# A change to a kernel

A Trainium2 kernel in raw Bass. Each change is traced through the code before it is run; then its result is given, and at the end why.

## The inputs

From the reference program:

~~~python
kernel_name = 'mk_perceiver_d1_seqx_r4_036f2e'
~~~

The reference program's inputs, by name, type and shape:

~~~text
x: float32 [1, 128, 512]
ctx_2048: float32 [1, 12544, 512]
mask_BxSxS2_ff0: float32 [1, 128, 12544]
L0_xattn_wq: float32 [512, 512]
L0_xattn_bq: float32 [512]
L0_xattn_wk: float32 [512, 512]
L0_xattn_bk: float32 [512]
L0_xattn_wv: float32 [512, 512]
L0_xattn_bv: float32 [512]
L0_xattn_wo: float32 [512, 512]
L0_xattn_bo: float32 [512]
L0_attn_Wq: float32 [512, 256]
L0_attn_Wk: float32 [512, 256]
L0_attn_Wkg1: float32 [512, 16]
L0_attn_Wkg2: float32 [16, 256]
L0_attn_bkg2: float32 [256]
L0_attn_Wv: float32 [512, 512]
L0_attn_Wg: float32 [512, 512]
L0_attn_bg: float32 [512]
L0_attn_Wo: float32 [512, 512]
L0_ffn_gate_w: float32 [16, 512]
L0_ffn_wg: float32 [16, 512, 256]
L0_ffn_wu: float32 [16, 512, 256]
L0_ffn_wd: float32 [16, 256, 512]
~~~

## The kernel

This version passes the check below. Parts that the changes do not touch are left out, as marked.

~~~python
from contextlib import ExitStack
import concourse.bass as bass
from concourse import mybir
ALU = mybir.AluOpType
ACT = mybir.ActivationFunctionType
AX = mybir.AxisListType
F32 = mybir.dt.float32
F32R = mybir.dt.float32r
BF16 = mybir.dt.bfloat16
U32 = mybir.dt.uint32
P = 128
T = 128
C = 512
CC = C // P
L = 12544
H = 16
D = C // H
G = 4
HG = H // G
KB = 512
KB0 = 256
NB = (L - KB0) // KB + 1
NT = KB // P
LOOP_PERIODS = (NB - 3) // 2
SLOTS = 8
GH = 8
GK = C // 2 // GH
GV = C // GH
GKT = C // 2 // P
E = 16
I = 256
EPS_LN = 1e-5
EPS_Q = 1e-8
QMAX = 127.0
ROUND = 12582912.0
BIG = 3.0e38
EXPERT_SLOTS = 11
CHUNKS_IN = ((), (0, 1), (2,), (3,))
def block_tiles(s):
    return KB0 // P if isinstance(s, int) and s == 0 else NT
def tiles_before(s):
    return 0 if isinstance(s, int) and s == 0 else NT * s - (NT - KB0 // P)
def perceiver_kernel(nc, x, ctx_first, ctx_rest, mask, wq, bq, wkT, bk, wvT, bv, wo, bo,
                     g_wq, g_wk, g_wkg1, g_wkg2, g_bkg2, g_wv, g_wg, g_bg, g_wo,
                     gateT, wg, wu, wd, eye, upper, expert_ids, out):
    ctx = ExitStack()
    with ctx:
        def sb(name, shape, dt=F32, where=ctx):
            return where.enter_context(nc.sbuf_tensor(name, shape, dt))
        def sem(name):
            return ctx.enter_context(nc.semaphore(name))
# ... lines 52 to 77 left out
        drop = sb("drop", [P, H], F32, att)
# ... lines 79 to 130 left out
        bank = {n: ctx.enter_context(nc.psum_tensor(f"bank_{n}", [P, 512], F32)) for n in names}
# ... lines 132 to 164 left out
        masked = sem("masked")
        drop_ready = sem("drop_ready")
# ... lines 167 to 170 left out
        group_applied = sem("group_applied")
        rescale_ready = sem("rescale_ready")
        rescale_turned = sem("rescale_turned")
        scaled = sem("scaled")
# ... lines 175 to 204 left out
        STACKED = 12 * 16
        def par(p, ph):
            return p, ph
        def keys_bank(s, g):
            if isinstance(s, int) and s == 0:
                return bank[("k", "v", "o", "a")[g]][:, 0:KB0]
            return bank["k"][:, :]
        block = ctx.enter_context(nc.Block())
        @block.sync
        def _(sp):
            def load_ctx(at, parity):
                if at is None:
                    sp.dma_start(raw[0][:, :, 0:KB0], ctx_first).then_inc(ctx_landed[0], 16)
                else:
                    sp.dma_start(raw[parity][:, :, :], ctx_rest[at]).then_inc(ctx_landed[parity], 16)
            def load_mask(at, parity):
                if isinstance(at, int) and at == 0:
                    sp.dma_start(mask_sb[0][:, 0:KB0], mask[:, 0:KB0]).then_inc(mask_landed[0], 16)
                else:
                    sp.dma_start(mask_sb[parity][:, :], mask[:, bass.ds(at, KB)])\
                      .then_inc(mask_landed[parity], 16)
            def stack_keys(g, width, made):
                sp.wait_ge(k_hi_ready, made)
                sp.wait_ge(k_lo_ready, made)
                for j in range(HG):
                    for r, part in enumerate((k_hi, k_lo, k_hi)):
                        sp.dma_start(k_stack[r * D:(r + 1) * D, HG * g + j, 0:width].bitcast(F32),
                                     part[g % 2][j * D:(j + 1) * D, 0:width].bitcast(F32))\
                          .then_inc(k_landed[g], 16)
            def period(p, half, parity, load=True, project=True):
                value = sp.snap if not isinstance(p, int) else int
                split_before = value(CC * (p + 1))
                block_at = value(p + 1)
# ... lines 238 to 240 left out
                if load:
                    sp.wait_ge(ctx_lo_ready, split_before)
                    sp.wait_ge(ctx_hi_ready, split_before)
                    load_ctx(block_at, parity)
                for q in range(G):
                    if project:
                        stack_keys(q, KB, keys_made[q])
                    if q == 3 and project and not (isinstance(p, int) and p + 2 >= NB):
                        sp.wait_ge(masked, masks_before)
                        load_mask(mask_at, parity)
            sp.dma_start(x_sb[:, :], x).then_inc(x_landed, 16)
            load_ctx(None, 0)
# ... lines 253 to 283 left out
            def load_expert(e):
                at = experts_at[e % EXPERT_SLOTS]
                for n, w in enumerate((wg, wu, wd)):
                    sp.dma_start(at[:, n, :].rearrange("p (c i) -> p c i", c=4 if n < 2 else 2),
                                 w[e].rearrange("(c p) i -> p c i", p=P))\
                      .then_inc(expert_landed[e % EXPERT_SLOTS], 16)
            for e in range(4):
                load_expert(e)
            sp.wait_ge(folded, NB)
            sp.wait_ge(kept_even, tiles_before(NB) * G // 2)
            for where, what in ((w_kg1[:, :, :], g_wkg1), (w_kg2[:, :], g_wkg2),
                                (bkg2_b[:, :], g_bkg2.partition_broadcast(P)),
                                (bg_b[:, :], g_bg.partition_broadcast(P)), (upper_sb[:, :], upper),
                                (gate_sb[:, :, :], gateT), (ids_sb[:, :], expert_ids.partition_broadcast(P))):
                sp.dma_start(where, what).then_inc(tail_landed, 16)
            for e in range(4, EXPERT_SLOTS):
                load_expert(e)
            for e in range(EXPERT_SLOTS, E):
                sp.wait_ge(down_done, e - EXPERT_SLOTS + 1)
                load_expert(e)
            sp.wait_ge(out_ready, 1)
            sp.dma_start(out, t0[:, :]).then_inc(out_landed, 16)
            sp.wait_ge(out_landed, 16)
        @block.tensor
        def _(pe):
            def project_keys(s, g, part):
                width = KB0 if isinstance(s, int) and s == 0 else KB
                slot = project_slot[0]
                if part == 0:
                    if g == 0:
                        pe.wait_ge(ctx_hi_ready, CC * (s + 1))
                        pe.wait_ge(ctx_lo_ready, CC * (s + 1))
                    if not (isinstance(s, int) and s == 0):
                        pe.wait_ge(k_lo_ready, G * s + g)
                steps = [(c, a, b) for c in range(CC)
                         for a, b in ((wk_hi, c_hi[slot]), (wk_hi, c_lo[slot]), (wk_lo, c_hi[slot]))]
                for n in range(part * 6, part * 6 + 6):
                    c, a, b = steps[n]
                    mm = nc.tensor.matmul(keys_bank(s, g), a[:, c, g * P:(g + 1) * P],
                                          b[:, c, 0:width], start=(n == 0), stop=(n == 11))
                if part == 1:
                    mm.then_inc(k_projected, 1)
            def project_values(s, t, part):
                slot = project_slot[0]
                if part == 0 and not (isinstance(s, int) and s == 0 and t == 0):
                    pe.wait_ge(v_ready, tiles_before(s) + t)
                steps = [(c, a, b) for c in range(CC)
                         for a, b in ((c_hi[slot], wv_hi), (c_hi[slot], wv_lo), (c_lo[slot], wv_hi))]
                for n in range(part * 6, part * 6 + 6):
                    c, a, b = steps[n]
                    mm = nc.tensor.matmul(bank["v"][:, :], a[:, c, t * P:(t + 1) * P], b[:, c, :],
                                          start=(n == 0), stop=(n == 11))
                if part == 1:
                    mm.then_inc(v_projected, 1)
            def score_pair(s, g, j):
                width = KB0 if isinstance(s, int) and s == 0 else KB
                n = H * s + HG * g + j
                if not (isinstance(n, int) and n == 0):
                    pe.wait_ge(masked, n)
                if j == 0:
                    pe.wait_ge(k_landed[g], STACKED * (s + 1))
                for h in (j, j + 1):
                    nc.tensor.matmul(ps_s[h % 2][:, 0:width], q_stack[:, HG * g + h, :],
                                     k_stack[:, HG * g + h, 0:width], start=True, stop=True).then_inc(scored, 1)
            def turn(s, g, t):
                n = tiles_before(s) * G + g * block_tiles(s) + t
                if t == 0:
                    pe.wait_ge(prob_ready, H * s + HG * (g + 1))
                if not (isinstance(s, int) and s == 0 and g == 0 and t < 2):
                    pe.wait_ge(kept_even if t % 2 == 0 else kept_odd, (n - t % 2) // 2 if isinstance(n, int) else tiles_before(s) * (G // 2) + (g * block_tiles(s) + t - t % 2) // 2)
                for j in range(HG):
                    tr = nc.tensor.transpose(ps_t[t % 2][:, j * T:(j + 1) * T],
                                             prob[:, (HG * g + j) % SLOTS, t * P:(t + 1) * P], ident[:, :])
                tr.then_inc(turned, 1)
            def apply(s, g, t, slot):
                n = tiles_before(s) * (G // 2) + (g * block_tiles(s) + t - t % 2) // 2
                pe.wait_ge(kept_even if t % 2 == 0 else kept_odd, n + 1)
                if t == 0 and g == 0:
                    pe.wait_ge(v_ready, tiles_before(s) + block_tiles(s))
                    if not (isinstance(s, int) and s == 0):
                        pe.wait_ge(folded, s)
                for j in range(HG):
                    h = HG * g + j
                    mm = nc.tensor.matmul(bank["o"][j * D:(j + 1) * D, g * T:(g + 1) * T],
                                          v_sb[slot][:, t, h * D:(h + 1) * D], probT[:, t, j * T:(j + 1) * T],
                                          start=(t == 0), stop=(t == block_tiles(s) - 1),
                                          tile_position=(0, j * D))
                if t == block_tiles(s) - 1:
                    mm.then_inc(group_applied, 1)
            def period(p, parity, project=True):
                project_slot[0] = (parity + 1) % 2
                nt = block_tiles(p)
                for q in range(G):
                    s, g = (p, q + 1) if q < 3 else (p + 1, 0)
                    if q < 3 or project:
                        score_pair(s, g, 0)
                    if project:
                        project_keys(p + 1, q, 0)
                        project_keys(p + 1, q, 1)
                    if q < 3 or project:
                        score_pair(s, g, 2)
                    turn(p, q, 0)
                    turn(p, q, 1)
                    if project:
                        project_values(p + 1, q, 0)
                    apply(p, q, 0, parity)
                    apply(p, q, 1, parity)
                    if nt > 2:
                        turn(p, q, 2)
                        turn(p, q, 3)
                    if project:
                        project_values(p + 1, q, 1)
                    if nt > 2:
                        apply(p, q, 2, parity)
                        apply(p, q, 3, parity)
                pe.wait_ge(rescale_ready, p + 1)
                for g in range(G):
                    tr = nc.tensor.transpose(bank["a"][:, g * T:(g + 1) * T],
                                             rescale_w[:, HG * g:HG * (g + 1), :].rearrange("p h d -> p (h d)"),
                                             ident[:, :])
                tr.then_inc(rescale_turned, 1)
            project_slot = [0]
            pe.wait_ge(w_hi_ready, 2 * CC)
            pe.wait_ge(w_lo_ready, 2 * CC)
            for g in range(G):
                project_keys(0, g, 0)
                project_keys(0, g, 1)
            pe.wait_ge(ident_ready, 1)
            pe.wait_ge(quant_ready, 1)
            xqT_ps = bank["t0"][:, :].bitcast(BF16)
            for c in range(CC):
                nc.tensor.transpose(xqT_ps[:, c * T:(c + 1) * T], xq[:, c * P:(c + 1) * P], ident_bf[:, :])
            nc.tensor.transpose(bank["t1"][:, 0:T], x_scale_w[:, :], ident[:, :]).then_inc(quant_turned, 1)
            def turn_weight():
                for c in range(CC):
                    view = ps_s[c // 2][:, :].bitcast(BF16)
                    for k in range(CC):
                        at = (c % 2) * C + k * P
                        tr = nc.tensor.transpose(view[:, at:at + P], w_q[:, k, c * P:(c + 1) * P], ident_bf[:, :])
                tr.then_inc(quant_turned, 1)
            pe.wait_ge(quant_ready, 2)
            turn_weight()
            pe.wait_ge(turned_kept, 2)
            for g in range(G):
                for c in range(CC):
                    mm = nc.tensor.matmul(bank["t0"][:, g * T:(g + 1) * T], wqT[:, c, g * P:(g + 1) * P],
                                          xqT[:, c, :], start=(c == 0), stop=(c == CC - 1))
            mm.then_inc(q_made, 1)
            pe.wait_ge(k_lo_ready, G)
            for t in range(KB0 // P):
                project_values(0, t, 0)
                project_values(0, t, 1)
            pe.wait_ge(quant_ready, 3)
            turn_weight()
            for k in range(CC):
                tr = nc.tensor.transpose(bank["o"][:, k * P:(k + 1) * P], wo_scale_w[:, k, :], ident[:, :])
            tr.then_inc(quant_turned, 1)
            pe.wait_ge(turned_kept, 4)
            pe.wait_ge(q_landed, STACKED)
            score_pair(0, 0, 0)
            score_pair(0, 0, 2)
            period(0, 0)
            with pe.Fori(0, LOOP_PERIODS) as i:
                period(2 * i + 1, 1)
                period(2 * i + 2, 0)
            period(NB - 2, (NB - 2) % 2)
            period(NB - 1, (NB - 1) % 2, project=False)
            pe.wait_ge(folded, NB)
            for g in range(G):
                tr = nc.tensor.transpose(bank["t0"][:, g * P:(g + 1) * P], acc[:, g, :], ident[:, :])
            tr.then_inc(pe_done, 1)
            pe.wait_ge(dve_done, 1)
            view = bank["t1"][:, :].bitcast(BF16)
            for c in range(CC):
                tr = nc.tensor.transpose(view[:, c * T:(c + 1) * T], o_q[:, c * P:(c + 1) * P], ident_bf[:, :])
            tr.then_inc(pe_done, 1)
            pe.wait_ge(dve_done, 2)
            for c in range(CC):
                mm = nc.tensor.matmul(bank["s0"][:, :], o_qT[:, c, :], woT[:, c, :], start=(c == 0), stop=(c == CC - 1))
            mm.then_inc(pe_done, 1)
            def turn_x(src, b):
                for c in range(CC):
                    tr = nc.tensor.transpose(bank[b][:, c * T:(c + 1) * T], src[:, c * P:(c + 1) * P], ident[:, :])
                tr.then_inc(pe_done, 1)
            pe.wait_ge(dve_done, 3)
            turn_x(t1, "t0")
            pe.wait_ge(dve_done, 4)
            pe.wait_ge(gla_landed, 16 * 5)
            pe.wait_ge(tail_landed, 16 * 7)
            for c in range(CC):
                mm = nc.tensor.matmul(bank["s0"][0:16, 0:T], w_kg1[:, c, :], xT[:, c, :], start=(c == 0), stop=(c == CC - 1))
            mm.then_inc(pe_done, 1)
            for n, w in enumerate((w_gq, w_gk)):
                for m in range(GKT):
                    for c in range(CC):
                        mm = nc.tensor.matmul(bank["k" if n == 0 else "v"][:, m * T:(m + 1) * T],
                                              w[:, c, m * P:(m + 1) * P], xT[:, c, :], start=(c == 0), stop=(c == CC - 1))
            mm.then_inc(pe_done, 1)
            pe.wait_ge(act_done, 2)
# ... lines 483 to 510 left out
            turn_x(t0, "v")
            pe.wait_ge(dve_done, 9)
            for c in range(CC):
                mm = nc.tensor.matmul(bank["o"][:, :], xT[:, c, :], w_go[:, c, :], start=(c == 0), stop=(c == CC - 1))
            mm.then_inc(pe_done, 1)
            pe.wait_ge(dve_done, 10)
            turn_x(t1, "t0")
            pe.wait_ge(dve_done, 11)
            for c in range(CC):
                mm = nc.tensor.matmul(bank["t1"][:, 0:E], xT[:, c, :], gate_sb[:, c, :], start=(c == 0), stop=(c == CC - 1))
            mm.then_inc(pe_done, 1)
            nc.tensor.matmul(bank["a"][:, :], ident[:, :], x_sb[:, :], start=True, stop=False)
            def up(e):
                at = experts_at[e % EXPERT_SLOTS]
                pe.wait_ge(expert_landed[e % EXPERT_SLOTS], 48 * (e // EXPERT_SLOTS + 1))
                if e >= 2:
                    pe.wait_ge(act_ready, e - 1)
                b = ps_s[e % 2]
                for n in range(2):
                    w = at[:, n, :].rearrange("p (c i) -> p c i", c=CC)
                    for c in range(CC):
                        mm = nc.tensor.matmul(b[:, n * I:(n + 1) * I], xT[:, c, :], w[:, c, :],
                                              start=(c == 0), stop=(c == CC - 1))
                mm.then_inc(up_done, 1)
            def turn_act(e):
                pe.wait_ge(act_ready, e + 1)
                b = bank["k" if e % 2 == 0 else "v"]
                if e >= 2:
                    pe.wait_ge(act_kept, e - 1)
                for n in range(I // P):
                    tr = nc.tensor.transpose(b[:, n * T:(n + 1) * T], act_e[e % 2][:, n * P:(n + 1) * P], ident[:, :])
                tr.then_inc(act_turned, 1)
            def down(e):
                pe.wait_ge(act_kept, e + 1)
                w = experts_at[e % EXPERT_SLOTS][:, 2, :].rearrange("p (c i) -> p c i", c=I // P)
                for n in range(I // P):
                    mm = nc.tensor.matmul(bank["a"][:, :], act_eT[e % 2][:, n, :], w[:, n, :],
                                          start=False, stop=(e == E - 1 and n == I // P - 1))
                mm.then_inc(down_done, 1)
            for e in range(E + 2):
                if e < E:
                    up(e)
                if e >= 2:
                    down(e - 2)
                if 1 <= e <= E:
                    turn_act(e - 1)
        @block.scalar
        def _(act):
            def split(s, half, slot, c):
                width = KB0 if isinstance(s, int) and s == 0 else KB
                nc.scalar.activation(c_hi[slot][:, c, 0:width], raw[slot][:, c, 0:width], ACT.Copy)\
                  .then_inc(ctx_hi_ready, 1)
            def keys_hi(s, g):
                width = KB0 if isinstance(s, int) and s == 0 else KB
                act.wait_ge(k_projected, G * s + g + 1)
                if g >= 2 or not (isinstance(s, int) and s == 0):
                    act.wait_ge(k_landed[(g - 2) % 4], STACKED * (s + 1) if g >= 2 else STACKED * s)
                nc.scalar.activation(k_hi[g % 2][:, 0:width], keys_bank(s, g), ACT.Identity,
                                     bias=bk_c[:, g:g + 1]).then_inc(k_hi_ready, 1)
            def exponentials(s, g, j, slot):
                width = KB0 if isinstance(s, int) and s == 0 else KB
                h = HG * g + j
                act.wait_ge(masked, H * s + h + 1)
                at = prob[:, h % SLOTS, 0:width]
                nc.scalar.activation(at, at, ACT.Exp, bias=neg_max[slot][:, h:h + 1], scale=-1.0,
                                     accum_out=row_sum[slot][:, h:h + 1]).then_inc(prob_ready, 1)
            def keep(s, g, t):
                n = tiles_before(s) * G + g * block_tiles(s) + t
                act.wait_ge(turned, n + 1)
                nc.scalar.activation(probT[:, t, :], ps_t[0][:, :], ACT.Copy).then_inc(kept_even, 1)
            def period(p, half, parity, project=True, split_next=True):
                nt = block_tiles(p)
                for q in range(G):
                    s, g = (p, q + 1) if q < 3 else (p + 1, 0)
                    slot = parity if q < 3 else (parity + 1) % 2
                    scores = q < 3 or project
                    if split_next:
                        if q == 1:
                            act.wait_ge(k_projected, G * (p + 1))
                            act.wait_ge(v_projected, tiles_before(p) + nt)
                            act.wait_ge(ctx_landed[parity], 16 * (half + 2))
                        for c in CHUNKS_IN[q]:
                            split(p + 2, None, parity, c)
                    if q == 3:
                        if not (isinstance(p, int) and p == 0):
                            act.wait_ge(folded, p)
                        act.wait_ge(drop_ready, (H // 2) * (p + 1))
                        nc.scalar.activation(rescale_w[:, :, :], drop[:, :].unsqueeze(2).to_broadcast([P, H, D]),
                                             ACT.Exp).then_inc(rescale_ready, 1)
                    if scores:
                        exponentials(s, g, 0, slot)
                        exponentials(s, g, 1, slot)
                    if project:
                        keys_hi(p + 1, q)
                    if scores:
                        exponentials(s, g, 2, slot)
                        exponentials(s, g, 3, slot)
                    keep(p, q, 0)
                    if nt > 2:
                        keep(p, q, 2)
            act.wait_ge(ctx_landed[0], 16)
            for c in range(CC):
                split(0, 0, 0, c)
            act.wait_ge(wk_landed, 16)
            for c in range(CC):
                nc.scalar.activation(wk_hi[:, c, :], wk_nat[:, c, :], ACT.Copy).then_inc(w_hi_ready, 1)
            act.wait_ge(wv_landed, 16)
            for c in range(CC):
                nc.scalar.activation(wv_hi[:, c, :], wv_nat[:, c, :], ACT.Copy).then_inc(w_hi_ready, 1)
            act.wait_ge(dve_chain, 3)
            nc.scalar.activation(col[:, 3:4], col[:, 2:3], ACT.Sqrt).then_inc(act_done, 1)
            act.wait_ge(bias_landed, 16 * 4)
            for g in range(G):
                keys_hi(0, g)
            act.wait_ge(q_ready, 1)
            nc.scalar.activation(q_hi[:, :, :], q_sb[:, :, :], ACT.Copy).then_inc(q_hi_ready, 1)
            act.wait_ge(w_lo_ready, 2 * CC)
            act.wait_ge(ctx_landed[1], 16)
            for c in range(CC):
                split(1, 0, 1, c)
            for j in range(HG):
                exponentials(0, 0, j, 0)
            period(0, 0, 0)
            with act.Fori(0, LOOP_PERIODS) as i:
                period(2 * i + 1, i, 1)
                period(2 * i + 2, i + 1, 0)
            period(NB - 2, (NB - 2) // 2, (NB - 2) % 2, split_next=False)
            period(NB - 1, (NB - 1) // 2, (NB - 1) % 2, project=False, split_next=False)
            def std(n):
                act.wait_ge(dve_done, n)
            act.wait_ge(var_ready, 1)
            nc.scalar.activation(col[:, 3:4], col[:, 2:3], ACT.Sqrt).then_inc(std_ready, 1)
            act.wait_ge(pe_done, 5)
            nc.scalar.activation(t2[0:16, 0:T], bank["s0"][0:16, 0:T], ACT.Copy).then_inc(act_done, 1)
            act.wait_ge(abs_ready, 1)
            nc.scalar.activation(t3[:, 0:C // 2], t3[:, 0:C // 2], ACT.Exp, scale=-1.0).then_inc(exp_neg, 1)
            act.wait_ge(exp_neg, 1)
            nc.scalar.activation(t3[:, 0:C // 2], t3[:, 0:C // 2], ACT.Ln, bias=one_c).then_inc(ln_ready, 1)
            act.wait_ge(pe_done, 10)
            nc.scalar.activation(t1[:, 0:C // 2], bank["t1"][:, 0:C // 2], ACT.Exp).then_inc(decay_ready, 1)
            nc.scalar.activation(t1[:, C // 2:C], bank["t1"][:, 0:C // 2], ACT.Exp, scale=-1.0).then_inc(decay_ready, 1)
            act.wait_ge(gate_ready, 1)
            nc.scalar.activation(t3[:, :], t3[:, :], ACT.Silu).then_inc(silu_ready, 1)
            act.wait_ge(var_ready, 2)
            nc.scalar.activation(small[:, 1, 0:GH], small[:, 0, 0:GH], ACT.Sqrt).then_inc(std_ready, 1)
            act.wait_ge(var_ready, 3)
            nc.scalar.activation(col[:, 3:4], col[:, 2:3], ACT.Sqrt).then_inc(std_ready, 1)
            act.wait_ge(logit_ready, 1)
            nc.scalar.activation(small[:, 2, :], small[:, 0, :], ACT.Exp, bias=col[:, 10:11],
                                 accum_out=col[:, 11:12]).then_inc(route_ready, 1)
            for e in range(E):
                act.wait_ge(up_done, e + 1)
                if e >= 2:
                    act.wait_ge(act_ready, e - 1)
                nc.scalar.activation(silu_e[e % 2][:, :], ps_s[e % 2][:, 0:I], ACT.Silu).then_inc(silu_done, 1)
        @block.gpsimd
        def _(pool):
            def split(s, slot, c):
                width = KB0 if isinstance(s, int) and s == 0 else KB
                pool.wait_ge(ctx_hi_ready, CC * s + c + 1)
                nc.gpsimd.tensor_tensor(c_lo[slot][:, c, 0:width], raw[slot][:, c, 0:width],
                                        c_hi[slot][:, c, 0:width].bitcast(F32), ALU.subtract)\
                  .then_inc(ctx_lo_ready, 1)
            def period(p, half, parity):
                for q in range(G):
                    for c in CHUNKS_IN[q]:
                        split(p + 2, parity, c)
            for c in range(CC):
                split(0, 0, c)
            for n, (hi, lo, src) in enumerate(((wk_hi, wk_lo, wk_nat), (wv_hi, wv_lo, wv_nat))):
                for c in range(CC):
                    pool.wait_ge(w_hi_ready, CC * n + c + 1)
                    nc.gpsimd.tensor_tensor(lo[:, c, :], src[:, c, :], hi[:, c, :].bitcast(F32),
                                            ALU.subtract).then_inc(w_lo_ready, 1)
            for c in range(CC):
                split(1, 1, c)
            period(0, 0, 0)
            with pool.Fori(0, LOOP_PERIODS) as i:
                period(2 * i + 1, i, 1)
                period(2 * i + 2, i + 1, 0)
            pool.wait_ge(scores_kept, 4)
            nc.gpsimd.affine_select(out=at_sb[:, :, :], in_=at_sb[:, :, :], compare_op=ALU.is_ge, fill=0.0,
                                    base=0, pattern=[[0, GH], [1, T]], channel_multiplier=-1).then_inc(pool_done, 1)
        @block.vector
        def _(dve):
            chained = [0]
            def link(ins):
                chained[0] += 1
                ins.then_inc(dve_chain, 1)
                dve.wait_ge(dve_chain, chained[0])
            def variance(src):
                link(nc.vector.bn_stats(stats[:, :], src))
                link(nc.vector.bn_aggr(col[:, 0:2], stats[:, :]))
                return nc.vector.tensor_scalar(col[:, 2:3], col[:, 1:2], EPS_LN, None, ALU.add)
            def normalise(dst, src):
                link(nc.vector.reciprocal(col[:, 4:5], col[:, 3:4]))
                return nc.vector.tensor_scalar(dst, src, col[:, 0:1], col[:, 4:5], ALU.subtract, ALU.mult)
            def scales(scale, inverse, src, n):
                link(nc.vector.tensor_reduce(scale, src, AX.X, ALU.max, apply_absolute_value=True))
                link(nc.vector.tensor_scalar(scale, scale, 1.0 / QMAX, EPS_Q, ALU.mult, ALU.max))
                link(nc.vector.reciprocal(inverse, scale))
            def rounded(dst, tmp):
                link(nc.vector.tensor_scalar(tmp, tmp, -ROUND, QMAX, ALU.add, ALU.min))
                return nc.vector.tensor_scalar(dst, tmp, -QMAX, None, ALU.max)
            def weight(scale, inverse):
                scales(scale, inverse, w_nat[:, :, :], CC)
                for k in range(CC):
                    ins = nc.vector.tensor_scalar(w_rnd[:, k, :], w_nat[:, k, :], inverse[:, k:k + 1], ROUND,
                                                  ALU.mult, ALU.add)
                link(ins)
                return rounded(w_q[:, :, :], w_rnd[:, :, :])
            def keys_lo(s, g):
                width = KB0 if isinstance(s, int) and s == 0 else KB
                dve.wait_ge(k_hi_ready, G * s + g + 1)
                if g >= 2 or not (isinstance(s, int) and s == 0):
                    dve.wait_ge(k_landed[(g - 2) % 4], STACKED * (s + 1) if g >= 2 else STACKED * s)
                nc.vector.scalar_tensor_tensor(out=k_lo[g % 2][:, 0:width], in0=keys_bank(s, g),
                                               scalar=bk_c[:, g:g + 1], in1=k_hi[g % 2][:, 0:width].bitcast(F32),
                                               op0=ALU.add, op1=ALU.subtract).then_inc(k_lo_ready, 1)
            def values(s, t, slot):
                dve.wait_ge(v_projected, tiles_before(s) + t + 1)
                nc.vector.tensor_tensor(v_sb[slot][:, t, :], bank["v"][:, :], bv_b[:, :], ALU.add)\
                  .then_inc(v_ready, 1)
            def mask_pair(s, g, j, slot, half):
                width = KB0 if isinstance(s, int) and s == 0 else KB
                n = H * s + HG * g + j
                if j == 0 and g == 0:
                    dve.wait_ge(mask_landed[slot], 16 * (half + 1))
                if isinstance(s, int) and s == 0 and g < 2:
                    pass
                else:
                    if j == 0:
                        gn = tiles_before(s) * G + g * block_tiles(s) if not (isinstance(s, int) and s == 0) else 0
                        if isinstance(s, int) and s == 0:
                            dve.wait_ge(turned, (g - 1) * (KB0 // P))
                        elif g == 0:
                            dve.wait_ge(turned, turned_before(s, g))
                        else:
                            dve.wait_ge(turned, turned_before(s, g))
                dve.wait_ge(scored, n + 2)
                if not (isinstance(n, int) and n == 0):
                    dve.wait_ge(masked, n)
                    ph = (HG * g + j - 2) % H
                    now, old = (slot, 1 - slot) if (g, j) != (0, 0) else (1 - slot, slot)
                    nc.vector.tensor_tensor(drop[:, ph:ph + 2], neg_max[now][:, ph:ph + 2],
                                            neg_max[old][:, ph:ph + 2], ALU.subtract).then_inc(drop_ready, 1)
                for h in (HG * g + j, HG * g + j + 1):
                    nc.vector.tensor_tensor_reduce(out=prob[:, h % SLOTS, 0:width], in0=ps_s[h % 2][:, 0:width],
                                                   in1=mask_sb[slot][:, 0:width], scale=-1.0,
                                                   scalar=neg_max[1 - slot][:, h:h + 1], op0=ALU.add, op1=ALU.min,
                                                   accum_out=neg_max[slot][:, h:h + 1]).then_inc(masked, 1)
            def turned_before(s, g):
                if g >= 2:
                    return tiles_before(s) * G + (g - 1) * NT
                if isinstance(s, int) and s == 1:
                    return (G + g - 1) * (KB0 // P)
                return tiles_before(s) * G - (1 - g) * NT
            def keep(s, g, t):
                n = tiles_before(s) * G + g * block_tiles(s) + t
                dve.wait_ge(turned, n + 1)
                nc.vector.tensor_copy(probT[:, t, :], ps_t[1][:, :]).then_inc(kept_odd, 1)
            def fold(s, slot):
                dve.wait_ge(group_applied, G * (s + 1))
                dve.wait_ge(prob_ready, H * (s + 1))
                flat = acc[:, :, :].rearrange("p g t -> p (g t)")
                dve.wait_ge(rescale_turned, s + 1)
                nc.vector.tensor_tensor(l_sum[:, :], l_sum[:, :], rescale_w[:, :, 0], ALU.mult).then_inc(scaled, 1)
                nc.vector.tensor_tensor(flat, flat, bank["a"][:, :], ALU.mult).then_inc(scaled, 1)
                dve.wait_ge(scaled, 2 * s + 2)
                nc.vector.tensor_tensor(l_sum[:, :], l_sum[:, :], row_sum[slot][:, :], ALU.add)
                nc.vector.tensor_tensor(flat, flat, bank["o"][:, :], ALU.add).then_inc(folded, 1)
            def period(p, half, parity, project=True):
                nt = block_tiles(p)
                for q in range(G):
                    s, g = (p, q + 1) if q < 3 else (p + 1, 0)
                    slot = parity if q < 3 else 1 - parity
                    mhalf = half if q < 3 else (half if parity == 0 else half + 1)
                    scores = q < 3 or project
                    if scores:
                        mask_pair(s, g, 0, slot, mhalf)
                    elif q == 3:
                        last_drop()
                    if q == 0 and not (isinstance(p, int) and p == 0):
                        fold(p - 1, 1 - parity)
                    if project:
                        keys_lo(p + 1, q)
                    if scores:
                        mask_pair(s, g, 2, slot, mhalf)
                    keep(p, q, 1)
                    if nt > 2:
                        keep(p, q, 3)
                    if project:
                        values(p + 1, q, 1 - parity)
            def last_drop():
                s = NB - 1
                dve.wait_ge(masked, H * NB)
                nc.vector.tensor_tensor(drop[:, H - 2:H], neg_max[s % 2][:, H - 2:H], neg_max[1 - s % 2][:, H - 2:H],
                                        ALU.subtract).then_inc(drop_ready, 1)
            dve.wait_ge(x_landed, 16)
            link(variance(x_sb[:, :]))
            nc.vector.memset(neg_max[1][:, :], BIG).then_inc(init_ready, 1)
            nc.vector.memset(l_sum[:, :], 0.0).then_inc(init_ready, 1)
            nc.vector.memset(acc[:, :, :], 0.0).then_inc(init_ready, 1)
            dve.wait_ge(act_done, 1)
            link(normalise(x_norm[:, :], x_sb[:, :]))
            scales(col[:, 5:6], col[:, 6:7], x_norm[:, :], 1)
            link(nc.vector.tensor_scalar(x_norm[:, :], x_norm[:, :], col[:, 6:7], ROUND, ALU.mult, ALU.add))
            link(rounded(xq[:, :], x_norm[:, :]))
            dve.wait_ge(const_landed, 16)
            nc.vector.tensor_copy(x_scale_w[:, :], col[:, 5:6].to_broadcast([P, P])).then_inc(quant_ready, 1)
            nc.vector.tensor_copy(ident_bf[:, :], ident[:, :]).then_inc(ident_ready, 1)
            dve.wait_ge(wq_landed, 16)
            link(weight(col[:, 12:16], col[:, 16:20]))
            nc.vector.memset(col[:, 8:9], 1.0).then_inc(quant_ready, 1)
            dve.wait_ge(quant_turned, 1)
            nc.vector.tensor_copy(xqT[:, :, :].rearrange("p c t -> p (c t)"),
                                  bank["t0"][:, :].bitcast(BF16)[:, 0:C]).then_inc(turned_kept, 1)
            nc.vector.tensor_copy(x_scale_b, bank["t1"][:, 0:T])
            def keep_weight(dst):
                nc.vector.tensor_copy(dst[:, 0:2, :].rearrange("p c o -> p (c o)"), ps_s[0][:, :].bitcast(BF16))
                return nc.vector.tensor_copy(dst[:, 2:4, :].rearrange("p c o -> p (c o)"), ps_s[1][:, :].bitcast(BF16))
            dve.wait_ge(quant_turned, 2)
            keep_weight(wqT).then_inc(turned_kept, 1)
            nc.vector.memset(col[:, 9:10], 0.0).then_inc(wo_free, 1)
            dve.wait_ge(bias_landed, 16 * 4)
            dve.wait_ge(q_made, 1)
            for g in range(G):
                ins = nc.vector.scalar_tensor_tensor(out=q_sb[:, g, :], in0=bank["t0"][:, g * T:(g + 1) * T],
                                                     scalar=col[:, 12 + g:13 + g], in1=x_scale_b, op0=ALU.mult, op1=ALU.mult)
            link(ins)
            for g in range(G):
                ins = nc.vector.tensor_scalar(q_sb[:, g, :], q_sb[:, g, :], bq_c[:, g:g + 1], float(D) ** -0.5,
                                              ALU.add, ALU.mult)
            ins.then_inc(q_ready, 1)
            for g in range(G):
                keys_lo(0, g)
            dve.wait_ge(q_hi_ready, 1)
            nc.vector.tensor_tensor(q_lo[:, :, :], q_sb[:, :, :], q_hi[:, :, :].bitcast(F32), ALU.subtract)\
              .then_inc(q_lo_ready, 1)
            for t in range(KB0 // P):
                values(0, t, 0)
            dve.wait_ge(wo_landed, 16)
            link(weight(col[:, 12:16], col[:, 16:20]))
            for k in range(CC):
                ins = nc.vector.tensor_copy(wo_scale_w[:, k, :], col[:, 12 + k:13 + k].to_broadcast([P, P]))
            ins.then_inc(quant_ready, 1)
            dve.wait_ge(quant_turned, 4)
            keep_weight(woT).then_inc(turned_kept, 1)
            nc.vector.tensor_copy(wo_scale_b[:, :], bank["o"][:, :]).then_inc(turned_kept, 1)
            mask_pair(0, 0, 0, 0, 0)
            mask_pair(0, 0, 2, 0, 0)
            period(0, 0, 0)
            with dve.Fori(0, LOOP_PERIODS) as i:
                period(2 * i + 1, i, 1)
                period(2 * i + 2, i + 1, 0)
            period(NB - 2, (NB - 2) // 2, (NB - 2) % 2)
            period(NB - 1, (NB - 1) // 2, (NB - 1) % 2, project=False)
            fold(NB - 1, (NB - 1) % 2)
            dve.wait_ge(folded, NB)
            link(nc.vector.reciprocal(col[:, 24:24 + H], l_sum[:, :]))
            dve.wait_ge(pe_done, 1)
            link(nc.vector.tensor_tensor(t0[:, :].rearrange("p (h d) -> p h d", h=H),
                                         bank["t0"][:, :].rearrange("p (h d) -> p h d", h=H),
                                         col[:, 24:24 + H].unsqueeze(2).to_broadcast([P, H, D]), ALU.mult))
            scales(col[:, 5:6], col[:, 6:7], t0[:, :], 1)
            link(nc.vector.tensor_scalar(t0[:, :], t0[:, :], col[:, 6:7], ROUND, ALU.mult, ALU.add))
            rounded(o_q[:, :], t0[:, :]).then_inc(dve_done, 1)
            dve.wait_ge(pe_done, 2)
            nc.vector.tensor_copy(o_qT[:, :, :].rearrange("p c t -> p (c t)"),
                                  bank["t1"][:, :].bitcast(BF16)[:, 0:C]).then_inc(dve_done, 1)
            dve.wait_ge(pe_done, 3)
            link(nc.vector.scalar_tensor_tensor(out=t0[:, :], in0=bank["s0"][:, :], scalar=col[:, 5:6],
                                                in1=wo_scale_b[:, :], op0=ALU.mult, op1=ALU.mult))
            link(nc.vector.tensor_tensor(t0[:, :], t0[:, :], bo_b[:, :], ALU.add))
            link(nc.vector.tensor_tensor(x_sb[:, :], x_sb[:, :], t0[:, :], ALU.add))
            variance(x_sb[:, :]).then_inc(var_ready, 1)
            nc.vector.memset(one_c, 1.0)
            dve.wait_ge(std_ready, 1)
            normalise(t1[:, :], x_sb[:, :]).then_inc(dve_done, 1)
            dve.wait_ge(pe_done, 4)
            nc.vector.tensor_copy(xT[:, :, :].rearrange("p c t -> p (c t)"), bank["t0"][:, :]).then_inc(dve_done, 1)
            dve.wait_ge(pe_done, 7)
            dve.wait_ge(tail_landed, 16 * 7)
            HC = C // 2
# ... lines 895 to 956 left out
            def keep_act(e):
                dve.wait_ge(act_turned, e + 1)
                if e >= 2:
                    dve.wait_ge(down_done, e - 1)
                nc.vector.tensor_copy(act_eT[e % 2][:, :, :].rearrange("p c t -> p (c t)"),
                                      bank["k" if e % 2 == 0 else "v"][:, 0:I]).then_inc(act_kept, 1)
# ... lines 963 to 974 left out
def kernel(**inputs):
# ... lines 976 to 1014 left out
    aps = {k: nc.dram_tensor(f"in_{k}", v.shape, _mybir.dt.from_np(v.dtype), kind="ExternalInput").ap()
           for k, v in arrays.items()}
    out = nc.dram_tensor("out_y", (T, C), _mybir.dt.float32, kind="ExternalOutput").ap()
# ... lines 1018 to 1021 left out
~~~

## The check

Each version is built for the chip and then run in the instruction-level simulator with its race detector on. The run must end, and the outputs must be finite and agree with the reference within bounds. A version can fail by a data race, a semaphore race, a deadlock, NaN or inf, wrong values, a read of memory that it has not written, or a refusal by the build. The simulator fills memory that was never written with NaN and refuses most reads of bytes that still belong to an earlier tile.

## Change 1, to the kernel above

~~~diff
--- before.py
+++ after.py
@@ -379,15 +379,16 @@
                         score_pair(s, g, 0)
                     if project:
                         project_keys(p + 1, q, 0)
+                    turn(p, q, 0)
+                    turn(p, q, 1)
+                    if project:
                         project_keys(p + 1, q, 1)
                     if q < 3 or project:
                         score_pair(s, g, 2)
-                    turn(p, q, 0)
-                    turn(p, q, 1)
+                    apply(p, q, 0, parity)
+                    apply(p, q, 1, parity)
                     if project:
                         project_values(p + 1, q, 0)
-                    apply(p, q, 0, parity)
-                    apply(p, q, 1, parity)
                     if nt > 2:
                         turn(p, q, 2)
                         turn(p, q, 3)
@@ -600,12 +601,12 @@
                     if scores:
                         exponentials(s, g, 0, slot)
                         exponentials(s, g, 1, slot)
+                    keep(p, q, 0)
                     if project:
                         keys_hi(p + 1, q)
                     if scores:
                         exponentials(s, g, 2, slot)
                         exponentials(s, g, 3, slot)
-                    keep(p, q, 0)
                     if nt > 2:
                         keep(p, q, 2)
             act.wait_ge(ctx_landed[0], 16)
@@ -792,11 +793,11 @@
                         last_drop()
                     if q == 0 and not (isinstance(p, int) and p == 0):
                         fold(p - 1, 1 - parity)
+                    keep(p, q, 1)
+                    if scores:
+                        mask_pair(s, g, 2, slot, mhalf)
                     if project:
                         keys_lo(p + 1, q)
-                    if scores:
-                        mask_pair(s, g, 2, slot, mhalf)
-                    keep(p, q, 1)
                     if nt > 2:
                         keep(p, q, 3)
                     if project:
~~~

### Trace

1. The hunks.
   - PE `period`: `turn(p, q, 0)` and `turn(p, q, 1)` move between the halves of `project_keys`, and applies 0 and 1 move before `project_values(p + 1, q, 0)`. This touches banks k, t0/t1, s0/s1, o and v, and `prob_ready`, `kept_*`, `k_projected`, `turned`.
   - ACT `period`: `keep(p, q, 0)` moves before `keys_hi`. This touches ps_t[0], probT, `kept_even`, `k_hi_ready`.
   - DVE `period`: the order becomes `keep(p, q, 1)`, `mask_pair(..., 2, ...)`, `keys_lo`. This touches ps_t[1], probT, drop, neg_max, prob, `masked`, `drop_ready`, `k_lo_ready`.

2. Is there a cycle of waits? Take p=1, q=1.
   - PE scores pair 0 of group 2, and DVE masks it. PE's turn 0 waits `prob_ready` >= 16+8=24, met by stage 0's exponentials.
   - ACT keep 0 and DVE keep 1 need only those turns. PE then runs the second key half, raising `k_projected`, and the second score pair, which waits on `masked` from pair 0.
   - DVE masks pair 2. ACT's `keys_hi` needs `k_projected`; DVE's `keys_lo` needs `k_hi_ready`. ACT's exponentials 2 and 3 need the mask that DVE issues before `keys_lo`.
   - Applies need keeps already issued. At q=0, `folded` comes from the fold that DVE issues before keep 1. No cycle appears.

3. Do the interleaved PE writes disturb an open group? `project_keys` accumulates in bank k for p+1 >= 1, since `keys_bank` returns another bank only for s == 0. The turns write ps_t, and the scores write ps_s. The Trainium skill's PSUM page clears bits only in the written bank, so the open k group keeps its sums.

4. Is probT overwritten before an apply reads it? Keep 0 waits `turned` >= n+1 from a transpose behind the previous stage's applies on PE. The Trainium skill's TensorE page says matmuls complete in program order. That closes it. Tiles 1 to 3 have the same chain.

5. Which order did `keys_lo` carry for the second mask pair? In `mask_pair`, apart from the first pair, DVE writes `drop[:, ph:ph + 2]`. At q=3 the pair belongs to (p+1, 0), so j=2 gives ph = 0 and writes `drop[:, 0:2]`. ACT at q=3 reads all of `drop[:, :]` into `rescale_w`, after `act.wait_ge(drop_ready, (H // 2) * (p + 1))`. That wait orders the read after the block's earlier writes; the next write to columns 0:2 needs a reverse edge.

6. Trace p=0, q=3. `mask_pair(1, 0, 0)` has n=16 and ph=14; it completes the eighth drop and releases ACT. Formerly DVE next ran `keys_lo(1, 3)`, waiting `k_hi_ready` >= 8. ACT raises that in `keys_hi(1, 3)`, behind the rescale read in its strict FIFO. So `dve.wait_ge(k_hi_ready, G * s + g + 1)` stood between read and overwrite. Now it comes after the overwrite.

7. Does another wait replace it?
   - `keep(0, 3, 1)` waits `turned` >= 8. Turn 0 of that stage waits `prob_ready` >= 16 and `kept_even` >= 3, both finished by ACT in stage 2, before the rescale. Turn 1 uses `kept_odd`, which is DVE's own.
   - `mask_pair(1, 0, 2)` has n=18. It waits `scored` >= 20 and `masked` >= 18; the `turned` wait is only for j == 0.
   - The score pair behind that needs `masked` >= 18, and PE's preceding keys need `k_lo_ready` >= 7, whose ACT half is stage 2.
   - PE waits on `rescale_ready` only at the end of the period, and its stage-3 apply waiting on `kept_even` follows `score_pair(1, 0, 2)`.
   
   Nothing reaching this write requires an ACT instruction at or after the rescale. ACT's read and DVE's write of drop columns 0:1 are unordered.

8. Does it recur? A middle trip p=5 has n=98 for the second pair of (6, 0), writing columns 0:2 while ACT's rescale for block 5 may still read. There ACT also waits `folded` >= 5, which is no reverse edge. At p=24 (NB=25) there is no next score pair; the last such stage is p=23.

9. Other uses of the lost order: prob slots of the second pair were released by the j=0 `turned` wait. ps_s reuse is held by `masked`. Bank k reuse by PE still waits for `k_lo_ready`, whose DVE reader itself follows the ACT read. These close. Parts of the sync engine's `period` are left out; they are unchanged and do not sit between this DVE write and ACT's read.

10. Weighing: the order of waits allows progress, so a hang is unlikely. The missing edge is first met at p=0, q=3, and is absent on every schedule even if ACT usually reads early enough to keep values right. The forecast is a data race on `drop`.

Verdict before the run: it fails with a data race (chance of passing: 4 in 100).

### Result

The version failed with a data race.

~~~text
RaceCondition: Single-core race (core 0)
WRITE(drop) without proper synchronization with prior op READ(drop) which is Activation instruction #49, but this WRITE is only synchronized with Activation instructions through #47.
Prior Instruction I-2571 : ACT Activation wait:S[drop_ready]>=8 out=[dt.float32@rescale_w_set:[[512, 128], [1, 512]]] in=[dt.float32@drop_set:[[16, 128], [1, 16], [0, 32]], 0, 1, 0] func=ActivationFunctionType.Exp  update:S[rescale_ready]++1
Current Instruction I-3338 : DVE TensorTensor wait:S[masked]>=18 out=[dt.float32@drop_set:[[16, 128], [1, 2]]] in=[dt.float32@neg_max1_set:[[16, 128], [1, 2]], dt.float32@neg_max0_set:[[16, 128], [1, 2]]] op=AluOpType.subtract  update:S[drop_ready]++1
~~~

## Trying a fix

Steps 5 to 7 found this: I-2571 is ACT's block-0 rescale read of `drop`, and I-3338 is `mask_pair(1, 0, 2)` writing columns 0:2 at n=18; DVE had seen ACT only through #47, the read being #49. A wait on `rescale_ready` supplies the reverse edge.

~~~diff
--- before.py
+++ after.py
@@ -749,4 +749,6 @@
                         else:
                             dve.wait_ge(turned, turned_before(s, g))
+                if g == 0 and j == 2 and not (isinstance(s, int) and s == 0):
+                    dve.wait_ge(rescale_ready, s)
                 dve.wait_ge(scored, n + 2)
                 if not (isinstance(n, int) and n == 0):
~~~

For block s, `rescale_ready` >= s means that ACT has read `drop` for block s-1. The eighth drop and the fold that ACT needs come earlier on DVE, so no cycle appears. Later drop writes follow this wait; the next increment needs later drops, so the count does not race. The new stage order may still hide another lost edge, but the printed chains for probT, prob, k and scores close. Chance of passing: 90 in 100.

The patched version passed the check.

The pass confirms that the missing edge behind `drop` is restored and that the added wait brings no deadlock; the patched version was not run on a chip. The patch cures the fault and keeps all of change 1's moves. It gives up the overlap of ACT's rescale read with DVE's second mask pair of group 0, from block 1 on. `last_drop` needs no such wait, since it follows that block's guarded pair.

## Why change 1 failed

The rule is the message's: a write must be ordered after another engine's earlier read of the same bytes. The Trainium skill's overview page calls unsynchronised access by independent engines a real hazard. Before change 1, the wait in `keys_lo` protected `drop` without naming it, through ACT's program order. On a chip (not run), a late ACT read would take block 1's differences for heads 0 and 1.

The trace in hindsight. The forecast before the run of change 1 was right. Steps 5 to 7 decided it, and they hold: they name the buffer, the overwritten columns, the lost wait and the waits that fail to replace it. Step 9 notes left-out parts of the sync engine's `period`, but the verdict does not rest on them. The patched version ran to the end, which bears out step 2's finding of no cycle for this order of turns, keeps and masks with one added wait.

To carry over. When a wait is moved later on an engine, list every buffer that engine reads or writes between the old and new place. Check whether that wait was the only edge that ordered such a write after another engine's earlier read or write of the same bytes, or such a read after its earlier write, even for a buffer the wait is not named for.
